# A change to a kernel

A Trainium2 kernel in raw Bass. Each change is traced through the code before it is run; then its result is given, and at the end why.

## The reference

~~~python
import numpy as np
import jax
import jax.numpy as jnp
def _softmax(x, axis=-1):
    return jax.nn.softmax(x, axis=axis)
def _gelu(x):
    return jax.nn.gelu(x, approximate=True)
def _silu(x):
    return jax.nn.silu(x)
def _sigmoid(x):
    return jax.nn.sigmoid(x)
def _layernorm(x, axis=-1, eps=1e-05):
    m = jnp.mean(x, axis=axis, keepdims=True)
    v = jnp.var(x, axis=axis, keepdims=True)
    return (x - m) / jnp.sqrt(v + eps)
def _scatter_add(tgt, idx, src, axis=0):
    return tgt.at[idx].add(src)
def _segment_sum(src, seg, n):
    return jax.ops.segment_sum(src, seg, n)
kernel_name = 'mk_seq_postln_d1_jaxref_r8_235fc1'
def setup_inputs(seed: int=0):
    np.random.seed(seed)
    _w = jnp.asarray
    def _L0_attn_setup():
        import jax, jax.numpy as jnp
        import numpy as np
        B, N, D, H = (4, 256, 128, 8)
        HD = D // H
        TEMPER = 1.0
        LN_EPS = 1e-05
        def _leaky(x):
            return jnp.where(x > 0, x, 0.01 * x)
        key = jax.random.key(seed)
        ks = jax.random.split(key, 6)
        return {'h': jax.random.normal(ks[0], (B, N, D), dtype=jnp.float32), 'Wl': jax.random.normal(ks[1], (D, D), dtype=jnp.float32) * D ** (-0.5), 'Wr': jax.random.normal(ks[2], (D, D), dtype=jnp.float32) * D ** (-0.5), 'att_l': jax.random.normal(ks[3], (1, HD), dtype=jnp.float32) * HD ** (-0.5), 'att_r': jax.random.normal(ks[4], (1, HD), dtype=jnp.float32) * HD ** (-0.5), 'Wf': jax.random.normal(ks[5], (D, D), dtype=jnp.float32) * D ** (-0.5), 'ln_gamma': jnp.ones((D,), dtype=jnp.float32), 'ln_beta': jnp.zeros((D,), dtype=jnp.float32)}
    _L0_attn_in = _L0_attn_setup()
    def _L0_ffn_setup():
        import jax, jax.numpy as jnp
        import numpy as np
        D_MODEL = 128
        D_HIDDEN = 512
        NUM_BANKS = 16
        NUM_SELECTED = 2
        key = jax.random.key(seed)
        ks = jax.random.split(key, 7)
        s = 0.02
        return {'tensor': jax.random.normal(ks[0], (4, 128, D_MODEL), dtype=jnp.float32), 'Wr': jax.random.normal(ks[1], (D_MODEL, NUM_BANKS), dtype=jnp.float32) * s, 'br': jnp.zeros((NUM_BANKS,), dtype=jnp.float32), 'W1': jax.random.normal(ks[2], (NUM_BANKS, D_MODEL, D_HIDDEN), dtype=jnp.float32) * s, 'b1': jnp.zeros((NUM_BANKS, D_HIDDEN), dtype=jnp.float32), 'W2': jax.random.normal(ks[3], (NUM_BANKS, D_HIDDEN, D_MODEL), dtype=jnp.float32) * s, 'b2': jnp.zeros((NUM_BANKS, D_MODEL), dtype=jnp.float32)}
    _L0_ffn_in = _L0_ffn_setup()
    _d = {'L0_attn_h': _L0_attn_in['h'], 'L0_attn_Wl': _L0_attn_in['Wl'], 'L0_attn_Wr': _L0_attn_in['Wr'], 'L0_attn_att_l': _L0_attn_in['att_l'], 'L0_attn_att_r': _L0_attn_in['att_r'], 'L0_attn_Wf': _L0_attn_in['Wf'], 'L0_attn_ln_gamma': _L0_attn_in['ln_gamma'], 'L0_attn_ln_beta': _L0_attn_in['ln_beta'], 'L0_ffn_Wr': _L0_ffn_in['Wr'], 'L0_ffn_br': _L0_ffn_in['br'], 'L0_ffn_W1': _L0_ffn_in['W1'], 'L0_ffn_b1': _L0_ffn_in['b1'], 'L0_ffn_W2': _L0_ffn_in['W2'], 'L0_ffn_b2': _L0_ffn_in['b2']}
    _x0 = _d['L0_attn_h']
    _d['L0_attn_h'] = jax.random.normal(jax.random.fold_in(jax.random.key(seed), 1), (8, 256, 128), dtype=_x0.dtype)
    del _x0
    return _d
def reference(L0_attn_h, L0_attn_Wl, L0_attn_Wr, L0_attn_att_l, L0_attn_att_r, L0_attn_Wf, L0_attn_ln_gamma, L0_attn_ln_beta, L0_ffn_Wr, L0_ffn_br, L0_ffn_W1, L0_ffn_b1, L0_ffn_W2, L0_ffn_b2):
    def _L0_attn_ref(h, Wl, Wr, att_l, att_r, Wf, ln_gamma, ln_beta):
        import jax, jax.numpy as jnp
        import numpy as np
        B, N, D, H = (4, 256, 128, 8)
        HD = D // H
        TEMPER = 1.0
        LN_EPS = 1e-05
        def _leaky(x):
            return jnp.where(x > 0, x, 0.01 * x)
        b, n, d = h.shape
        fl = (h @ Wl.T).reshape(b, n, H, HD).transpose(0, 2, 1, 3)
        fr = (h @ Wr.T).reshape(b, n, H, HD).transpose(0, 2, 1, 3)
        sl = jnp.einsum('bhnd,d->bhn', _leaky(fl), att_l[0])
        sr = jnp.einsum('bhnd,d->bhn', _leaky(fr), att_r[0])
        score = (sl[:, :, :, None] + sr[:, :, None, :]) / TEMPER
        p = jax.nn.softmax(score, axis=-1)
        ctx = jnp.einsum('bhnm,bhmd->bhnd', p, fr)
        h_sa = ctx.transpose(0, 2, 1, 3).reshape(b, n, d)
        fh = h_sa @ Wf.T
        y = h + fh
        mu = jnp.mean(y, axis=-1, keepdims=True)
        var = jnp.mean(jnp.square(y - mu), axis=-1, keepdims=True)
        return (y - mu) * jax.lax.rsqrt(var + LN_EPS) * ln_gamma + ln_beta
    def _L0_ffn_ref(tensor, Wr, br, W1, b1, W2, b2):
        import jax, jax.numpy as jnp
        import numpy as np
        D_MODEL = 128
        D_HIDDEN = 512
        NUM_BANKS = 16
        NUM_SELECTED = 2
        logits = jnp.einsum('bsd,de->bse', tensor, Wr) + br
        probs = jax.nn.softmax(logits, axis=-1)
        topv, topi = jax.lax.top_k(probs, NUM_SELECTED)
        gate = jnp.sum(jax.nn.one_hot(topi, NUM_BANKS, dtype=tensor.dtype) * topv[..., None], axis=-2)
        h = jax.nn.relu(jnp.einsum('bsd,edh->bseh', tensor, W1) + b1)
        y = jnp.einsum('bseh,ehm->bsem', h, W2) + b2
        out = jnp.einsum('bse,bsem->bsm', gate, y)
        return out
    x = L0_attn_h
    x = _layernorm(x + _L0_attn_ref(x, L0_attn_Wl, L0_attn_Wr, L0_attn_att_l, L0_attn_att_r, L0_attn_Wf, L0_attn_ln_gamma, L0_attn_ln_beta), axis=-1)
    x = _layernorm(x + _L0_ffn_ref(x, L0_ffn_Wr, L0_ffn_br, L0_ffn_W1, L0_ffn_b1, L0_ffn_W2, L0_ffn_b2), axis=-1)
    return x
_drawn_inputs = setup_inputs
def setup_inputs(seed=0):
    import zlib
    import numpy as np
    out = dict(_drawn_inputs(seed))
    spreads = {'L0_attn_ln_gamma': (1.0, 0.2),
     'L0_attn_ln_beta': (0.0, 0.1),
     'L0_ffn_br': (0.0, 0.619),
     'L0_ffn_b1': (0.0, 0.8),
     'L0_ffn_b2': (0.0, 0.625)}
    factors = {'L0_attn_Wl': 8.0,
     'L0_attn_att_l': 8.0,
     'L0_ffn_Wr': 3.81,
     'L0_ffn_W1': 7.143,
     'L0_ffn_W2': 5.526}
    for name, (base, spread) in spreads.items():
        noise = np.random.default_rng([zlib.crc32(name.encode()), seed]).standard_normal(out[name].shape)
        drawn = base * np.exp(spread * noise) if base else spread * noise
        out[name] = jnp.asarray(drawn.astype(out[name].dtype))
    for name, factor in factors.items():
        out[name] = (out[name] * factor).astype(out[name].dtype)
    return out
~~~

## The kernel

This version passes the check below. Parts that the changes do not touch are left out, as marked.

~~~python
import numpy as np
import concourse.bass as bass
from concourse import mybir
from contextlib import ExitStack
P = 128
B, N, D = 8, 256, 128
H, HD = 8, 16
E, F = 16, 512
TOK = B * N
NT = TOK // P
NCH = 4
TC = NT // NCH
CW = TC * P
FC = F // P
K2 = 2
# ... lines 16 to 24 stand in the diff
          ("turn", 12.46), ("mix", 15.87), ("norm1", 19.86), ("norm2", 22.79), ("turn_x1", 24.56),
          ("logits", 28.31), ("rank", 28.74), ("dispatch0", 31.76), ("dispatch1", 33.76), ("dispatch2", 35.76),
          ("dispatch3", 37.76))
STARTS = (0, 6.12, 14.12, 22.12)
ORDER = [(j, name) for _, j, name in sorted((STARTS[j] + at, j, name) for name, at in STAGES for j in range(NCH))]
def columns(widths):
    at, out = 0, {}
    for name, w in widths:
        out[name] = (at, at + w)
        at += w
    return out, at
# ... lines 36 to 43 stand in the diff
    def put(name, a):
        where, (lo, hi) = (c0, CCOLS0[name]) if name in CCOLS0 else (c, CCOLS[name])
        where[:, lo:hi] = a
    p = np.arange(P)[:, None]
    e = np.arange(E)
    put("same_head", p // HD == np.arange(D)[None] // HD)
    put("head_of", p // HD == np.arange(H)[None])
    put("head_first", p == HD * np.arange(H)[None])
    put("ident", p == np.arange(P)[None])
    put("before", p < np.arange(P)[None])
# ... lines 54 to 66 stand in the diff
    f32, bf16, f16 = mybir.dt.float32, mybir.dt.bfloat16, mybir.dt.float16
    i32, u32 = mybir.dt.int32, mybir.dt.uint32
    ALU, ACT, AX = mybir.AluOpType, mybir.ActivationFunctionType, mybir.AxisListType.X
    ctx = ExitStack()
    with ctx:
        def sb(name, shape, dt=f32):
            return ctx.enter_context(nc.sbuf_tensor(name, shape, dt))
        def sem(name):
            return ctx.enter_context(nc.semaphore(name))
        par0, par, con0, con = sb("par0", [P, PW0]), sb("par", [P, PW]), sb("con0", [P, CWID0]), sb("con", [P, CWID])
        views = {}
        for t, cols in ((par0, PCOLS0), (par, PCOLS), (con0, CCOLS0), (con, CCOLS)):
            for name, (lo, hi) in cols.items():
                views[name] = t[:, lo:hi]
        h_sb = sb("h_sb", [P, NT, D])
        ht_sb = sb("ht_sb", [D, TOK])
# ... lines 83 to 87 left out
        ones_bf = sb("ones_bf", [P, P], bf16)
# ... lines 89 to 91 left out
        h_beta = sb("h_beta", [P, NT, D])
        gates = sb("gates", [P, 2, NT, E])
# ... lines 94 to 119 left out
        x1_rows = sb("x1_rows", [P, NT, W])
        x1t = sb("x1t", [D, 2, CW])
        lg = sb("lg", [P, NT, E])
        top = sb("top", [P, NT, 8])
        topi = sb("topi", [P, NT, 8], u32)
        pick = sb("pick", [P, NT, K2, E])
        both = sb("both", [P, NT, E], bf16)
        exin = sb("exin", [P, NT, E + 1])
        exo = sb("exo", [P, NT, E + 1])
        esum = sb("esum", [P, NT])
        g12 = sb("g12", [P, NT, K2])
# ... lines 131 to 138 stand in the diff
        endt = sb("endt", [P, E])
# ... lines 140 to 147 stand in the diff
        bank = sb("bank", [1, Q + DEPTH], i32)
        dst = sb("dst", [P, Q], i32)
        xg = sb("xg", [P, DEPTH, W])
# ... lines 151 to 158 stand in the diff
        x1 = x1_rows[:, :, 0:D]
        ya, yb, res = h_sb, ht_sb[:, :].rearrange("p (t d) -> p t d", d=D), h_beta
        bk = [ctx.enter_context(nc.psum_tensor(f"bank{i}", [P, 512], f32)) for i in range(8)]
        ps_fr, ps_fl, ps_sr, ps_row, ps_g, ps_mix, ps_rt = bk[0:2], bk[2], bk[3], bk[4], bk[5], bk[6], bk[7]
        ps_sl, ps_stat = ps_row[:, 0:32], ps_row[:, 32:64]
        ps_lg, ps_rank, ps_count = ps_rt[:, 0:64], ps_rt[:, 128:208], ps_rt[:, 192:208]
        ps_tiles, ps_byq, ps_gt, ps_bias = bk[3], bk[2], bk[1], bk[2:4]
        ps_h, ps_x, ps_y = (bk[0:2], bk[2:4]), (bk[4], bk[7]), bk[5:7]
        par0_in, par_in, con0_in, con_in = sem("par0_in"), sem("par_in"), sem("con0_in"), sem("con_in")
        h_in = [sem(f"h_in{j}") for j in range(NCH)]
        ht_in = [sem(f"ht_in{j}") for j in range(NCH)]
# ... lines 170 to 177 stand in the diff
        sr_ready, negmax_ready, col_ready, csumd_ready = (
            sem("sr_ready"), sem("negmax_ready"), sem("col_ready"), sem("csumd_ready"))
        sl_ready, g_ready, g_copied = sem("sl_ready"), sem("g_ready"), sem("g_copied")
        d1_ready, row_ready = sem("d1_ready"), sem("row_ready")
        scale_ready, scale_t_ready, scale_t_copied = sem("scale_ready"), sem("scale_t_ready"), sem("scale_t_copied")
        fh_ready, y_ready = sem("fh_ready"), sem("y_ready")
        mv_ready = [sem(f"mv_ready{n}") for n in range(3)]
        rstd_ready = [sem(f"rstd_ready{n}") for n in range(3)]
        centred, x1_low, x1_high = sem("centred"), sem("x1_low"), sem("x1_high")
        x1t_ready, x1t_copied = sem("x1t_ready"), sem("x1t_copied")
# ... lines 188 to 195 stand in the diff
            sem("gates_ready"), sem("gates_turned"), sem("gates_t_ready"), sem("bias_ready"), sem("base_ready"))
        x_in = [sem(f"x_in{k}") for k in range(DEPTH)]
        scattered = [sem(f"scattered{k}") for k in range(DEPTH)]
        xt_done, xt_copied, dst_ready = sem("xt_done"), sem("xt_copied"), sem("dst_ready")
        w1_ready, up_low, up_high = sem("w1_ready"), sem("up_low"), sem("up_high")
        relu_dve, relu_act = sem("relu_dve"), sem("relu_act")
        down_done, yo_ready = sem("down_done"), sem("yo_ready")
        ya_in = [sem(f"ya_in{j}") for j in range(NCH)]
        yb_in = [sem(f"yb_in{j}") for j in range(NCH)]
        y1_scaled, y2_added, y1_added, res_ready, last_halves, out_done = (
            sem("y1_scaled"), sem("y2_added"), sem("y1_added"), sem("res_ready"), sem("last_halves"), sem("out_done"))
# ... lines 207 to 209 left out
        yb_v = y_rows[0:TOK, :].rearrange("(b p u) d -> p b (u d)", p=P, u=2)
        ya_v = y_rows[TOK:2 * TOK, :].rearrange("(b p u) d -> p b (u d)", p=P, u=2)
# ... lines 212 to 217 left out
        def loop(engine, step):
            full = Q // DEPTH
            for k in range(DEPTH):
                step(k, k, 0)
            with engine.Fori(1, full) as i:
                for k in range(DEPTH):
                    step(DEPTH * i + k, k, i)
            for q in range(DEPTH * full, Q):
                step(q, q % DEPTH, full)
# ... lines 227 to 233 left out
        def _(sp):
            sp.dma_start(par0[:, :], first_params[:, :]).then_inc(par0_in, 16)
            for j in range(NCH):
                sp.dma_start(ht_sb[:, j * CW:(j + 1) * CW], h_t[:, j * CW:(j + 1) * CW]).then_inc(ht_in[j], 16)
            for j in range(NCH):
                sp.dma_start(by_batch(h_sb, j), h_v[:, 2 * j:2 * j + 2, :]).then_inc(h_in[j], 16)
            for e in range(0, E, 4):
                sp.dma_start(w1_sb[:, e * F:(e + 4) * F], w1[:, e * F:(e + 4) * F]).then_inc(w_in, 16)
                sp.dma_start(w2_sb[:, e * F:(e + 4) * F], w2[:, e * F:(e + 4) * F]).then_inc(w_in, 16)
            sp.dma_start(b1_sb[:, :], b1[:, :]).then_inc(b_in, 16)
            sp.wait_ge(b2_cleared, 1)
# ... lines 245 to 260 stand in the diff
                sp.dma_start(xg[:, k, :], x_rows[bass.ds(at, P), :]).then_inc(x_in[k], 16)
            loop(sp, fetch)
            for k in range(DEPTH):
                sp.wait_ge(scattered[k], 16 * len(range(k, Q, DEPTH)))
            for j in range(NCH):
                sp.dma_start(by_batch(ya, j), ya_v[:, 2 * j:2 * j + 2, :]).then_inc(ya_in[j], 16)
                sp.dma_start(by_batch(yb, j), yb_v[:, 2 * j:2 * j + 2, :]).then_inc(yb_in[j], 16)
            for j in range(NCH):
                sp.wait_ge(res_ready, j + 1)
                if j >= NCH - 2:
                    sp.wait_ge(last_halves, j - NCH + 3)
                sp.dma_start(out_v[:, 2 * j:2 * j + 2, :], by_batch(res, j)).then_inc(out_done, 16)
            sp.wait_ge(out_done, 16 * NCH)
        @block.scalar
        def _(act):
# ... lines 276 to 289 left out
            def factors(j):
# ... lines 291 to 294 left out
                for b in range(2):
                    nc.scalar.activation(col[:, s, b * N:(b + 1) * N], ps_sr[:, b * N:(b + 1) * N], ACT.Exp,
                                         bias=stat[:, j, b:b + 1],
                                         accum_out=stat[:, j, 2 + b:3 + b]).then_inc(col_ready, 1)
# ... lines 299 to 319 left out
            def turn_x1(j):
                act.wait_ge(x1t_ready, j + 1)
                nc.scalar.activation(x1t[:, j % 2, :], ps_rt[:, :], ACT.Copy).then_inc(x1t_copied, 1)
            def rank(j):
                act.wait_ge(exin_ready, j + 1)
# ... lines 325 to 335 stand in the diff
                e = act.snap(held[k % 2], min_val=0, max_val=E - 1)
                nc.scalar.activation(w1_now[:, k % 2, :], w1_sb[:, bass.ds(e * F, F)], ACT.Copy).then_inc(w1_ready, 1)
            def relu_high(q, k):
                act.wait_ge(up_high, q + 1)
                if not known(q) or q >= 2:
                    act.wait_ge(down_done, q - 1)
                for c in range(FC // 2, FC):
                    ins = nc.scalar.activation(hid[:, k % 2, c, :],
                                               ps_h[k % 2][1][:, (c % 2) * P:(c % 2 + 1) * P], ACT.Relu,
                                               bias=by_q[:, c, bass.ds(q, 1)])
# ... lines 346 to 350 left out
            def step(q, k, i):
                if not known(q) or q + 1 < Q:
# ... lines 353 to 365 left out
        def _(pool):
            links = [0]
            def link(ins):
                links[0] += 1
                ins.then_inc(pool_link, 1)
                pool.wait_ge(pool_link, links[0])
# ... lines 372 to 381 stand in the diff
                if n == 0:
                    nc.gpsimd.tensor_tensor(rstd[:, n, j, :], ve[:, n, j, :], views["minus_half"],
                                            ALU.pow).then_inc(rstd_ready[n], 1)
                    return
                link(nc.gpsimd.tensor_tensor(rstd[:, n, j, :], ve[:, n, j, :], views["minus_half"], ALU.pow))
                nc.gpsimd.tensor_tensor(shift[:, n, j, :], negmean[:, n, j, :], rstd[:, n, j, :],
                                        ALU.mult).then_inc(rstd_ready[n], 1)
            def project(j):
                s = j % 2
                pool.wait_ge(pos_l_ready, j + 1)
                nc.gpsimd.tensor_tensor(leaky_l[:, s, :], leaky_l[:, s, :], neg_l[:, s, :],
                                        ALU.subtract).then_inc(leaky_l_ready, 1)
# ... lines 394 to 397 left out
                nc.gpsimd.tensor_tensor(h_beta[:, tiles(j), :], h_sb[:, tiles(j), :],
                                        views["beta"].unsqueeze(1).to_broadcast([P, TC, D]),
                                        ALU.add).then_inc(hbeta_ready, 1)
# ... lines 401 to 404 left out
            def dispatch(t):
                def scatter(j):
                    if t == 0:
                        pool.wait_ge(x1_low, j + 1)
# ... lines 409 to 414 stand in the diff
                                                     bass.IndirectOffsetOnAxis(ap=slot[:, k:k + 1], axis=0),
                                                     x1_rows[:, TC * j + t, :], None).then_inc(dispatched, 16)
                return scatter
            in_order(project=project, mix=mix, norm1=norm1, dispatch0=dispatch(0), dispatch1=dispatch(1),
                     dispatch2=dispatch(2), dispatch3=dispatch(3))
            for q in range(Q):
                pool.wait_ge(yo_ready, q + 1)
                nc.gpsimd.indirect_dma_start(y_rows[:, :], bass.IndirectOffsetOnAxis(ap=dst[:, q:q + 1], axis=0),
                                             yo[:, q % DEPTH, :], None).then_inc(scattered[q % DEPTH], 16)
            def add_y1(j):
                pool.wait_ge(y1_scaled, j + 1)
                pool.wait_ge(y2_added, j + 1)
                nc.gpsimd.tensor_tensor(ya[:, tiles(j), :], ya[:, tiles(j), :], yb[:, tiles(j), :],
                                        ALU.add).then_inc(y1_added, 1)
# ... lines 429 to 435 left out
        def _(dve):
            links = [0]
            def link(ins):
                links[0] += 1
                ins.then_inc(dve_link, 1)
                dve.wait_ge(dve_link, links[0])
            dve.wait_ge(par0_in, 16)
            dve.wait_ge(con0_in, 16)
            nc.vector.tensor_scalar(att_r_blk[:, :], views["same_head"], views["att_r"], None, ALU.mult)
            nc.vector.tensor_scalar(att_l_blk[:, :], views["head_of"], views["att_l"], None,
                                    ALU.mult).then_inc(blocks_ready, 1)
            def project(j):
# ... lines 448 to 451 left out
                if j == 0:
                    dve.wait_ge(con_in, 16)
                    nc.vector.tensor_copy(before_bf[:, :], views["before"]).then_inc(before_ready, 1)
# ... lines 455 to 458 left out
            def factors(j):
                s = j % 2
                for b in range(2):
                    dve.wait_ge(col_ready, 2 * j + b + 1)
                    ins = nc.vector.scalar_tensor_tensor(junk[:, b, :], col[:, s, b * N:(b + 1) * N], 1.0,
                                                         ps_fr[s][:, b * N:(b + 1) * N], ALU.mult, ALU.mult,
                                                         accum_out=csum[:, j, b:b + 1])
                link(ins)
                if j >= 2:
                    dve.wait_ge(g_ready, j - 1)
                nc.vector.tensor_tensor(csumd[:, s, :, :], views["head_of"].unsqueeze(1).to_broadcast([D, 2, H]),
                                        csum[:, j, :].unsqueeze(2).to_broadcast([D, 2, H]), ALU.mult)
                nc.vector.tensor_tensor(statd[:, s, :, :], views["head_first"].unsqueeze(1).to_broadcast([D, 4, H]),
                                        stat[:, j, :].unsqueeze(2).to_broadcast([D, 4, H]),
                                        ALU.mult).then_inc(csumd_ready, 1)
# ... lines 474 to 477 left out
            def weigh(j):
# ... lines 479 to 484 left out
                nc.vector.tensor_tensor(quad(d1[:, :]), quad(d0[:, :]), negr, ALU.subtract).then_inc(d1_ready, 1)
            def scales(j):
# ... lines 487 to 491 left out
                nc.vector.tensor_tensor(scale[:, s, :, :].rearrange("p t h -> p (t h)"), row[:, :], rden[:, :],
                                        ALU.mult).then_inc(scale_ready, 1)
            def moments(n, x, j):
# ... lines 495 to 500 left out
                if n:
                    nc.vector.tensor_scalar(negmean[:, n, j, :], mv[:, n, j, :, 0], -1.0, None, ALU.mult)
                nc.vector.tensor_scalar(ve[:, n, j, :], mv[:, n, j, :, 1], LN_EPS, None,
                                        ALU.add).then_inc(mv_ready[n], 1)
            def mix(j):
                dve.wait_ge(h_in[j], 16)
                dve.wait_ge(fh_ready, j + 1)
                nc.vector.tensor_tensor(x1[:, tiles(j), :], by_tile(ps_mix), h_sb[:, tiles(j), :],
                                        ALU.add).then_inc(y_ready, 1)
# ... lines 510 to 513 left out
                for t in range(TC):
                    ins = nc.vector.scalar_tensor_tensor(x1[:, TC * j + t, :], x1[:, TC * j + t, :],
                                                         mv[:, 0, j, t, 0:1], views["gamma"], ALU.subtract, ALU.mult)
                ins.then_inc(centred, 1)
            def norm1(j):
# ... lines 519 to 521 left out
                for t in range(TC):
                    ins = nc.vector.scalar_tensor_tensor(x1[:, TC * j + t, :], x1[:, TC * j + t, :],
                                                         rstd[:, 0, j, t:t + 1], h_beta[:, TC * j + t, :],
                                                         ALU.mult, ALU.add)
                link(ins)
                moments(1, x1, j)
            def norm2(j):
                dve.wait_ge(rstd_ready[1], j + 1)
                for t in range(TC // 2):
                    ins = nc.vector.tensor_scalar(x1[:, TC * j + t, :], x1[:, TC * j + t, :], mv[:, 1, j, t, 0:1],
                                                  rstd[:, 1, j, t:t + 1], ALU.subtract, ALU.mult)
                ins.then_inc(x1_low, 1)
            def logits(j):
                T = tiles(j)
                dve.wait_ge(lg_ready, j + 1)
                link(nc.vector.tensor_tensor(lg[:, T, :], ps_lg.rearrange("p (t e) -> p t e", t=TC),
                                             views["gate_b"].unsqueeze(1).to_broadcast([P, TC, E]), ALU.add))
                for t in range(TC * j, TC * (j + 1)):
                    ins = nc.vector.max(top[:, t, :], lg[:, t, :])
                link(ins)
                for t in range(TC * j, TC * (j + 1)):
                    ins = nc.vector.max_index(topi[:, t, :], top[:, t, :], lg[:, t, :])
                link(ins)
                link(nc.vector.tensor_tensor(
                    pick[:, T, :, :], views["iota_e"].unsqueeze(1).unsqueeze(1).to_broadcast([P, TC, K2, E]),
                    topi[:, T, 0:K2].unsqueeze(3).to_broadcast([P, TC, K2, E]), ALU.is_equal))
                nc.vector.tensor_tensor(both[:, T, :], pick[:, T, 0, :], pick[:, T, 1, :],
                                        ALU.add).then_inc(both_ready, 1)
                nc.vector.tensor_tensor(exin[:, T, 0:E], lg[:, T, :], top[:, T, 0:1].to_broadcast([P, TC, E]),
                                        ALU.subtract)
                nc.vector.tensor_tensor(exin[:, T, E:E + 1], top[:, T, 1:2], top[:, T, 0:1],
                                        ALU.subtract).then_inc(exin_ready, 1)
                nc.vector.tensor_copy(x1_rows[:, T, D + 1:D + 2], topi[:, T, 0:1])
            def rank(j):
                T = tiles(j)
                T2 = slice(TC * K2 * j, TC * K2 * (j + 1))
                dve.wait_ge(rank_ready, j + 1)
                nc.vector.tensor_tensor(
                    rsel[:, :, :, :], pick[:, T, :, :],
                    ps_rank[:, 0:TC * E].rearrange("p (t e) -> p t e", t=TC).unsqueeze(2)
                    .to_broadcast([P, TC, K2, E]), ALU.mult).then_inc(rank_read, 1)
                dve.wait_ge(rank_read, j + 1)
                ranks = rankf[:, j % 2, :]
                link(nc.vector.tensor_reduce(ranks, rsel[:, :, :, :].rearrange("p t k e -> p (t k) e"), AX, ALU.add))
                nc.vector.scalar_tensor_tensor(slot[:, T2].rearrange("p (t k) -> p t k", k=K2), topi[:, T, 0:K2],
# ... lines 567 to 574 stand in the diff
                link(nc.vector.tensor_reduce(esum[:, T], exo[:, T, 0:E], AX, ALU.add))
                link(nc.vector.reciprocal(g12[:, T, 0], esum[:, T]))
                link(nc.vector.tensor_tensor(g12[:, T, 1], exo[:, T, E], g12[:, T, 0], ALU.mult))
            in_order(project=project, scores=scores, factors=factors, weigh=weigh, scales=scales, mix=mix, norm1=norm1,
                     norm2=norm2, logits=logits, rank=rank)
            link(nc.vector.tensor_reduce(ntl[:, :], by_bank(cmp), AX, ALU.add))
# ... lines 581 to 600 stand in the diff
            link(nc.vector.tensor_tensor(gates[:, 0, :, :], pick[:, :, 0, :],
                                         g12[:, :, 0:1].to_broadcast([P, NT, E]), ALU.mult))
            link(nc.vector.tensor_tensor(gates[:, 1, :, :], pick[:, :, 1, :],
                                         g12[:, :, 1:2].to_broadcast([P, NT, E]), ALU.mult))
            nc.vector.tensor_tensor(gates[:, 0, :, :], gates[:, 0, :, :], gates[:, 1, :, :],
                                    ALU.add).then_inc(gates_ready, 1)
# ... lines 607 to 612 left out
            def relu_low(q, k, c):
                if c == 0:
                    dve.wait_ge(up_low, q + 1)
                nc.vector.tensor_scalar(hid[:, k % 2, c, :], ps_h[k % 2][0][:, c * P:(c + 1) * P],
                                        by_q[:, c, bass.ds(q, 1)], 0.0, ALU.add, ALU.max).then_inc(relu_dve, 1)
            def copy_y(q, k, i):
                dve.wait_ge(down_done, q + 1)
                if not known(q) or q >= DEPTH:
                    dve.wait_ge(scattered[k], 16 * i)
                nc.vector.tensor_copy(yo[:, k, :], ps_y[k % 2][:, 0:D]).then_inc(yo_ready, 1)
# ... lines 623 to 639 stand in the diff
            relu_low(0, 0, 0)
# ... lines 641 to 646 stand in the diff
                    copy_xt(q + 2, k + 2)
                more = not known(q) or q + 1 < Q
                n = 2 if not known(q) or q + 2 < Q else 1
                if k % 2:
                    index_parts(q + 1, (k + 1) % DEPTH, n)
                if more:
                    relu_low(q + 1, k + 1, 0)
                if k % 2:
                    index_rows(q + 1, (k + 1) % DEPTH, n)
# ... lines 656 to 663 stand in the diff
                nc.vector.tensor_tensor(base[:, tiles(j), :], by_tile(ps_bias[j % 2]), x1[:, tiles(j), :],
                                        ALU.add).then_inc(base_ready, 1)
            def add_y2(j):
                dve.wait_ge(yb_in[j], 16)
                for t in range(TC * j, TC * (j + 1)):
                    ins = nc.vector.scalar_tensor_tensor(yb[:, t, :], yb[:, t, :], g12[:, t, 1:2], base[:, t, :],
                                                         ALU.mult, ALU.add)
# ... lines 671 to 681 left out
            for j in range(NCH - 2, NCH):
                dve.wait_ge(rstd_ready[2], j + 1)
                for t in range(TC // 2):
                    ins = nc.vector.tensor_scalar(res[:, TC * j + t, :], ya[:, TC * j + t, :], mv[:, 2, j, t, 0:1],
                                                  rstd[:, 2, j, t:t + 1], ALU.subtract, ALU.mult)
                ins.then_inc(last_halves, 1)
        @block.tensor
        def _(pe):
            ident = views["ident"]
            def project(j):
# ... lines 692 to 698 left out
                nc.tensor.matmul(ps_fr[s][:, :], views["wr_t"], rows, start=True, stop=True).then_inc(fr_ready, 1)
                if j:
                    pe.wait_ge(pos_l_ready, j)
                nc.tensor.matmul(ps_fl[:, :], views["wl_t"], rows, start=True, stop=True).then_inc(fl_ready, 1)
# ... lines 703 to 710 left out
            def weigh(j):
# ... lines 712 to 725 left out
                for b in range(2):
                    ins = nc.tensor.matmul(ps_g[0:H, b * D:(b + 1) * D], csumd[:, s, b, :], views["wf_t"],
                                           start=True, stop=True)
                ins.then_inc(g_ready, 1)
            def turn(j):
# ... lines 731 to 736 left out
                for t in range(TC):
                    ins = nc.tensor.transpose(ps_mix[0:H, t * P:(t + 1) * P], scale[:, s, t, :], ident)
# ... lines 739 to 747 left out
            def turn_x1(j):
# ... lines 749 to 752 left out
                for t in range(TC):
                    ins = nc.tensor.transpose(ps_rt[:, t * P:(t + 1) * P], x1[:, TC * j + t, :], ident)
                ins.then_inc(x1t_ready, 1)
            def logits(j):
                pe.wait_ge(x1t_copied, j + 1)
                for t in range(TC):
                    ins = nc.tensor.matmul(ps_lg[:, E * t:E * (t + 1)], x1t[:, j % 2, t * P:(t + 1) * P],
                                           views["gate_w"], start=True, stop=True)
                ins.then_inc(lg_ready, 1)
            def rank(j):
# ... lines 763 to 773 stand in the diff
                ins.then_inc(rank_ready, 1)
            in_order(project=project, scores=scores, weigh=weigh, turn=turn, mix=mix, turn_x1=turn_x1, logits=logits,
                     rank=rank)
            pe.wait_ge(row_bank_ready, 1)
# ... lines 778 to 784 stand in the diff
            for c in range(FC + 1):
                which = b1_sb[:, c * P:(c + 1) * P] if c < FC else views["bank_no"][0:E, :]
                ins = nc.tensor.matmul(ps_byq[:, c * Q:(c + 1) * Q], which, bank_hot[:, :], start=True, stop=True)
            ins.then_inc(by_q_summed, 1)
            pe.wait_ge(gates_ready, 1)
            for j in range(NCH):
                ins = nc.tensor.transpose(ps_gt[0:TC * E, j * P:(j + 1) * P],
                                          gates[:, 0, tiles(j), :].rearrange("p t e -> p (t e)"), ident)
            ins.then_inc(gates_turned, 1)
            held = [pe.alloc_register(f"pe_bank{k}") for k in range(2)]
            def turn_x(q, k, i):
                pe.wait_ge(x_in[k % DEPTH], 16 * (i + 1))
                nc.tensor.transpose(ps_x[k % 2][:, 0:P], xg[:, k % DEPTH, 0:D], ident).then_inc(xt_done, 1)
            def up(q, k):
                pe.wait_ge(xt_copied, q + 1)
                pe.wait_ge(w1_ready, q + 1)
                for c in range(FC):
# ... lines 802 to 807 left out
            def down(q, k):
                e = pe.snap(held[k % 2], min_val=0, max_val=E - 1)
                pe.wait_ge(relu_dve, 2 * (q + 1))
                for c in range(FC):
                    if c == FC // 2:
                        pe.wait_ge(relu_act, q + 1)
                    ins = nc.tensor.matmul(ps_y[k % 2][:, 0:D], hid[:, k % 2, c, :],
                                           w2_sb[:, bass.ds(e * F + c * P, P)], start=c == 0, stop=c == FC - 1)
# ... lines 816 to 821 left out
            def step(q, k, i):
                if not known(q) or q + 2 < Q:
                    turn_x(q + 2, k + 2, i + (k + 2) // DEPTH)
                if not known(q) or q + 1 < Q:
                    up(q + 1, k + 1)
                pe.reg_load(held[k % 2], bank[0:1, bass.ds(q, 1)])
# ... lines 828 to 835 left out
def kernel(L0_attn_h, L0_attn_Wl, L0_attn_Wr, L0_attn_att_l, L0_attn_att_r, L0_attn_Wf, L0_attn_ln_gamma,
# ... lines 837 to 839 left out
    a = [np.asarray(x) for x in (L0_attn_h, L0_attn_Wl, L0_attn_Wr, L0_attn_att_l, L0_attn_att_r, L0_attn_Wf,
# ... lines 841 to 843 left out
    def rows(v):
        return np.broadcast_to(v.reshape(1, -1), (P, v.size))
    c0, c = shape_constants()
    ins = {
        "h": h,
        "h_t": h.reshape(B, P, 2, D).transpose(3, 0, 2, 1).reshape(D, TOK),
        "first_params": np.concatenate([wr.T, wl.T, np.tile(att_r.reshape(-1), H)[:, None],
                                        np.tile(att_l.reshape(-1), H)[:, None]], axis=1),
# ... lines 852 to 859 left out
    ins = {k: np.ascontiguousarray(v) for k, v in ins.items()}
# ... lines 861 to 863 left out
    x_rows = nc.dram_tensor("x_rows", (XROWS, W), mybir.dt.float32, kind="Internal").ap()
# ... lines 865 to 868 left out
~~~

## The check

Each version is built for the chip and then run in the instruction-level simulator with its race detector on. The run must end, and the outputs must be finite and agree with the reference within bounds. A version can fail by a data race, a semaphore race, a deadlock, NaN or inf, wrong values, a read of memory that it has not written, or a refusal by the build. The simulator fills memory that was never written with NaN and refuses most reads of bytes that still belong to an earlier tile.

## Change 1, to the kernel above

~~~diff
--- before.py
+++ after.py
@@ -16,9 +16,8 @@
 Q = (TOK * K2 + E * (P - 1)) // P
 LN_EPS = 1e-5
 REGION = TOK + P
-REG_T = REGION // P
-XROWS = E * REGION + P
-W = D + 3
+XROWS = E * REGION
+W = D + 2
 DEPTH = 4
 YROWS = K2 * TOK + Q * P
 STAGES = (("project", 0), ("scores", 5.82), ("factors", 5.92), ("weigh", 8.96), ("scales", 10.96),
@@ -36,8 +35,8 @@
 PCOLS0, PW0 = columns([("wr_t", D), ("wl_t", D), ("att_r", 1), ("att_l", 1)])
 PCOLS, PW = columns([("wf_t", D), ("gamma", D), ("beta", D), ("gate_w", E), ("gate_b", E)])
 CCOLS0, CWID0 = columns([("same_head", D), ("head_of", H), ("head_first", H)])
-CCOLS, CWID = columns([("ident", P), ("before", P), ("token", NT), ("iota_e", E), ("bank_no", P), ("dump", Q), ("pad_row", 3),
-                       ("region", E), ("bank_before", E * E), ("tile_floor", E * E), ("tile", 1), ("start", E),
+CCOLS, CWID = columns([("ident", P), ("before", P), ("token", NT), ("iota_e", E), ("bank_no", P), ("dump", Q),
+                       ("region", E), ("bank_before", E * E), ("tile_floor", E * E), ("tile", 1), ("upturned", 1),
                        ("minus_half", TC)])
 def shape_constants():
     c0, c = np.zeros((P, CWID0), np.float32), np.zeros((P, CWID), np.float32)
@@ -54,13 +53,12 @@
     put("token", N * (np.arange(NT)[None] // 2) + 2 * p + np.arange(NT)[None] % 2)
     put("iota_e", e[None])
     put("bank_no", p)
-    put("dump", P * np.arange(Q)[None])
-    put("pad_row", np.concatenate([K2 * TOK + p, np.full_like(p, -1), np.ones_like(p)], axis=1))
+    put("dump", K2 * TOK + P * np.arange(Q)[None] + p)
+    put("upturned", 2 * P - 1 - p)
     put("region", REGION * e[None])
     put("bank_before", (e[None, :] < e[:, None]).reshape(1, -1))
-    put("tile_floor", np.broadcast_to(P * e[None, :], (E, E)).reshape(1, -1))
+    put("tile_floor", np.broadcast_to(P * e[None, :] + P, (E, E)).reshape(1, -1))
     put("tile", p)
-    put("start", REG_T * e[None] + p - E * REG_T)
     put("minus_half", -0.5)
     return c0, c
 def routed_block(nc, h, h_t, first_params, params, first_consts, consts, w1, w2, b1, b2, out, x_rows, y_rows):
@@ -131,8 +129,8 @@
         rsel = sb("rsel", [P, TC, K2, E])
         rankf = sb("rankf", [P, 2, TC * K2])
         slot = sb("slot", [P, NT * K2], i32)
-        pads_at = sb("pads_at", [1, E], i32)
         pad_rows = sb("pad_rows", [P, W])
+        row_end = sb("row_end", [P, E])
         ntl = sb("ntl", [P, E])
         cmp = sb("cmp", [P, E * E])
         off = sb("off", [P, E])
@@ -140,8 +138,11 @@
         past = sb("past", [P, E])
         within = sb("within", [P, E])
         start = sb("start_", [P, E])
-        junk_e = sb("junk_e", [P, 2, E])
-        row_bank = sb("row_bank", [P, 2])
+        junk_e = sb("junk_e", [P, 3, E])
+        left = sb("left", [P, E])
+        row_bank = sb("row_bank", [P, 3])
+        filled = sb("filled", [P, Q])
+        dump_at = sb("dump_at", [P, Q])
         bank_hot = sb("bank_hot", [E, Q])
         by_q = sb("by_q", [P, FC + 1, Q])
         tile_row = sb("tile_row", [1, Q], i32)
@@ -151,8 +152,9 @@
         xt = sb("xt", [D, 2, P])
         yo = sb("yo", [P, DEPTH, D])
         first = sb("first", [P, 2])
-        dump = sb("dump_", [P, 2])
         row_no = sb("row_no", [P, 2])
+        row_in = sb("row_in", [P, 2])
+        tags = xg[:, :, D:W]
         w1_now = leaky_r
         hid = leaky_l[:, :, :].rearrange("p k (c t) -> p k c t", c=FC)
         base = h_beta
@@ -170,8 +172,8 @@
         w_in, b_in, b2_cleared = sem("w_in"), sem("b_in"), sem("b2_cleared")
         ones_ready, blocks_ready, before_ready = sem("ones_ready"), sem("blocks_ready"), sem("before_ready")
         hbeta_ready, tags_ready = sem("hbeta_ready"), sem("tags_ready")
-        dve_link, pool_link, parts_link, row_no_link = (
-            sem("dve_link"), sem("pool_link"), sem("parts_link"), sem("row_no_link"))
+        dve_link, pool_link, parts_link, row_no_link, row_in_link = (
+            sem("dve_link"), sem("pool_link"), sem("parts_link"), sem("row_no_link"), sem("row_in_link"))
         fr_ready, fl_ready = sem("fr_ready"), sem("fl_ready")
         low_r_ready, pos_l_ready = sem("low_r_ready"), sem("pos_l_ready")
         leaky_r_ready, leaky_l_ready = sem("leaky_r_ready"), sem("leaky_l_ready")
@@ -188,8 +190,8 @@
         lg_ready, both_ready, rank_ready, rank_read = (
             sem("lg_ready"), sem("both_ready"), sem("rank_ready"), sem("rank_read"))
         exin_ready, exo_ready = sem("exin_ready"), sem("exo_ready")
-        slot_ready, dispatched, pads_at_ready, pads_ready, pads_out = (
-            sem("slot_ready"), sem("dispatched"), sem("pads_at_ready"), sem("pads_ready"), sem("pads_out"))
+        slot_ready, dispatched, pads_ready, pads_out = (
+            sem("slot_ready"), sem("dispatched"), sem("pads_ready"), sem("pads_out"))
         row_bank_ready, tiles_turned, tiles_ready = sem("row_bank_ready"), sem("tiles_turned"), sem("tiles_ready")
         bank_hot_ready, by_q_summed, by_q_ready = sem("bank_hot_ready"), sem("by_q_summed"), sem("by_q_ready")
         gates_ready, gates_turned, gates_t_ready, bias_ready, base_ready = (
@@ -245,16 +247,12 @@
             for t in range(TC):
                 sp.dma_start(b2_sb[E * t:E * (t + 1), t, :], b2[:, :]).then_inc(b_in, 16)
             sp.wait_ge(pads_ready, 1)
-            sp.dma_start(x_rows[E * REGION:E * REGION + P, :], pad_rows[:, :]).then_inc(pads_out, 16)
-            sp.wait_ge(pads_at_ready, 1)
-            for e in range(0, E, 2):
-                at = sp.value_load(pads_at[0:1, e:e + 1], min_val=e * REGION, max_val=e * REGION + TOK)
-                sp.dma_start(x_rows[bass.ds(at, P), :], pad_rows[:, :]).then_inc(pads_out, 16)
+            sp.dma_start(x_rows.rearrange("(e r) w -> r e w", r=REGION)[0:P, :, :],
+                         pad_rows[:, :].unsqueeze(1).to_broadcast([P, E, W])).then_inc(pads_out, 16)
             sp.wait_ge(tiles_ready, 1)
             sp.wait_ge(dispatched, 16 * NT * K2)
-            sp.wait_ge(pads_out, 16 * (E + 1))
             def fetch(q, k, i):
-                at = sp.value_load(tile_row[0:1, bass.ds(q, 1)], min_val=0, max_val=E * REGION)
+                at = sp.value_load(tile_row[0:1, bass.ds(q, 1)], min_val=0, max_val=E * REGION - P)
                 if not known(q) or q >= DEPTH:
                     sp.wait_ge(xt_done, q - DEPTH + 1)
                     sp.wait_ge(dst_ready, q - DEPTH + 1)
@@ -325,11 +323,6 @@
                 nc.scalar.activation(exo[:, tiles(j), :], exin[:, tiles(j), :], ACT.Exp).then_inc(exo_ready, 1)
             in_order(project=project, factors=factors, weigh=weigh, scales=scales, turn=turn, norm2=norm2,
                      turn_x1=turn_x1, rank=rank)
-            act.wait_ge(pads_ready, 1)
-            act.wait_ge(pads_at_ready, 1)
-            for e in range(1, E, 2):
-                at = act.value_load(pads_at[0:1, e:e + 1], min_val=e * REGION, max_val=e * REGION + TOK)
-                act.dma_start(x_rows[bass.ds(at, P), :], pad_rows[:, :]).then_inc(pads_out, 16)
             held = [act.alloc_register(f"act_bank{k}") for k in range(2)]
             def load_w1(q, k):
                 act.reg_load(held[k % 2], bank[0:1, bass.ds(q, 1)])
@@ -372,10 +365,8 @@
             nc.gpsimd.memset(ones[:, :], 1.0)
             nc.gpsimd.memset(ones_bf[:, :], 1.0).then_inc(ones_ready, 1)
             nc.gpsimd.memset(b2_sb[:, :, :], 0.0).then_inc(b2_cleared, 1)
-            nc.gpsimd.memset(pad_rows[:, 0:D], 0.0)
-            nc.gpsimd.memset(x1_rows[:, :, D + 2:D + 3], 0.0)
+            nc.gpsimd.memset(pad_rows[:, :], 0.0).then_inc(pads_ready, 1)
             pool.wait_ge(con_in, 16)
-            nc.gpsimd.tensor_copy(pad_rows[:, D:W], views["pad_row"]).then_inc(pads_ready, 1)
             nc.gpsimd.tensor_copy(x1_rows[:, :, D:D + 1], views["token"].unsqueeze(2)).then_inc(tags_ready, 1)
             def rsqrt(n, j):
                 pool.wait_ge(mv_ready[n], j + 1)
@@ -409,6 +400,8 @@
                         pool.wait_ge(x1_high, j + 1)
                         pool.wait_ge(tags_ready, 1)
                         pool.wait_ge(slot_ready, j + 1)
+                        if j == 0:
+                            pool.wait_ge(pads_out, 16)
                     for c in range(K2):
                         k = K2 * (TC * j + t) + c
                         nc.gpsimd.indirect_dma_start(x_rows[:, :],
@@ -567,8 +560,7 @@
                                                float(REGION), ranks.rearrange("p (t k) -> p t k", k=K2),
                                                ALU.mult, ALU.add).then_inc(slot_ready, 1)
                 if j == NCH - 1:
-                    nc.vector.tensor_tensor(pads_at[:, :], ps_count[0:1, :], views["region"][0:1, :],
-                                            ALU.add).then_inc(pads_at_ready, 1)
+                    nc.vector.tensor_tensor(row_end[:, :], ps_count, views["region"], ALU.add)
                     link(nc.vector.tensor_tensor(by_bank(cmp), by_bank(views["tile_floor"]),
                                                  ps_count.unsqueeze(2).to_broadcast([P, E, E]), ALU.is_lt))
                 dve.wait_ge(exo_ready, j + 1)
@@ -581,20 +573,27 @@
             link(nc.vector.tensor_tensor(by_bank(cmp), by_bank(views["bank_before"]),
                                          ntl[:, :].unsqueeze(1).to_broadcast([P, E, E]), ALU.mult))
             link(nc.vector.tensor_reduce(off[:, :], by_bank(cmp), AX, ALU.add))
-            nc.vector.tensor_scalar(start[:, :], off[:, :], -1.0, None, ALU.mult)
+            nc.vector.tensor_scalar(left[:, :], off[:, :], views["tile"], float(P), ALU.subtract, ALU.mult)
             link(nc.vector.tensor_tensor(endt[:, :], off[:, :], ntl[:, :], ALU.add))
-            nc.vector.tensor_tensor(start[:, :], start[:, :], views["start"], ALU.add)
+            nc.vector.tensor_tensor(left[:, :], left[:, :], ps_count, ALU.add)
             link(nc.vector.tensor_scalar(past[:, :], endt[:, :], views["tile"], None, ALU.is_le))
+            nc.vector.scalar_tensor_tensor(start[:, :], left[:, :], 2.0 * P, left[:, :], ALU.min, ALU.subtract)
             link(nc.vector.scalar_tensor_tensor(within[:, :], off[:, :], views["tile"], past[:, :], ALU.is_le,
                                                 ALU.subtract))
+            link(nc.vector.tensor_tensor(start[:, :], start[:, :], row_end[:, :], ALU.add))
+            nc.vector.scalar_tensor_tensor(junk_e[:, 2, :], left[:, :], 2.0 * P, within[:, :], ALU.min, ALU.mult,
+                                           accum_out=row_bank[:, 2:3])
             nc.vector.scalar_tensor_tensor(junk_e[:, 0, :], start[:, :], 1.0, within[:, :], ALU.mult, ALU.mult,
                                            accum_out=row_bank[:, 0:1])
             nc.vector.scalar_tensor_tensor(junk_e[:, 1, :], views["iota_e"], 1.0, within[:, :], ALU.mult, ALU.mult,
                                            accum_out=row_bank[:, 1:2]).then_inc(row_bank_ready, 1)
             dve.wait_ge(tiles_turned, 1)
-            nc.vector.tensor_scalar(tile_row[:, :], ps_tiles[0:1, 0:Q], float(E * REG_T), float(P), ALU.add, ALU.mult)
+            nc.vector.tensor_copy(tile_row[:, :], ps_tiles[0:1, 0:Q])
             nc.vector.tensor_copy(bank[:, 0:Q], ps_tiles[0:1, Q:2 * Q]).then_inc(tiles_ready, 1)
             nc.vector.tensor_copy(bank_hot[:, :], ps_tiles[0:E, 2 * Q:3 * Q]).then_inc(bank_hot_ready, 1)
+            link(nc.vector.tensor_scalar(filled[:, :], ps_tiles[:, 3 * Q + P:4 * Q + P], views["upturned"], None, ALU.is_gt))
+            link(nc.vector.tensor_tensor(dump_at[:, :], filled[:, :], views["dump"], ALU.mult))
+            nc.vector.tensor_tensor(dump_at[:, :], views["dump"], dump_at[:, :], ALU.subtract)
             dve.wait_ge(by_q_summed, 1)
             nc.vector.tensor_copy(by_q[:, :, :].rearrange("p c q -> p (c q)"),
                                   ps_byq[:, 0:(FC + 1) * Q]).then_inc(by_q_ready, 1)
@@ -623,17 +622,19 @@
             def index_parts(q, k, n=2):
                 if not known(q) or q:
                     dve.wait_ge(dst_ready, q)
-                tag = xg[:, k:k + n, :]
-                nc.vector.tensor_tensor(first[:, 0:n], tag[:, :, D + 1], by_q[:, FC, bass.ds(q, n)], ALU.is_equal)
-                nc.vector.tensor_tensor(dump[:, 0:n], tag[:, :, D + 2], views["dump"][:, bass.ds(q, n)],
-                                        ALU.mult).then_inc(parts_link, n)
+                nc.vector.tensor_tensor(first[:, 0:n], tags[:, k:k + n, 1], by_q[:, FC, bass.ds(q, n)],
+                                        ALU.is_equal).then_inc(parts_link, n)
             def index_rows(q, k, n=2):
                 dve.wait_ge(parts_link, q + n)
-                nc.vector.scalar_tensor_tensor(row_no[:, 0:n], first[:, 0:n], float(TOK), xg[:, k:k + n, D],
+                nc.vector.scalar_tensor_tensor(row_no[:, 0:n], first[:, 0:n], float(TOK), tags[:, k:k + n, 0],
                                                ALU.mult, ALU.add).then_inc(row_no_link, n)
+            def index_in(q, k, n=2):
+                dve.wait_ge(row_no_link, q + n)
+                nc.vector.tensor_tensor(row_in[:, 0:n], row_no[:, 0:n], filled[:, bass.ds(q, n)],
+                                        ALU.mult).then_inc(row_in_link, n)
             def index(q, k, n=2):
-                dve.wait_ge(row_no_link, q + n)
-                nc.vector.tensor_tensor(dst[:, bass.ds(q, n)], row_no[:, 0:n], dump[:, 0:n],
+                dve.wait_ge(row_in_link, q + n)
+                nc.vector.tensor_tensor(dst[:, bass.ds(q, n)], row_in[:, 0:n], dump_at[:, bass.ds(q, n)],
                                         ALU.add).then_inc(dst_ready, n)
             copy_xt(0, 0)
             copy_xt(1, 1)
@@ -641,6 +642,7 @@
             relu_low(0, 0, 1)
             index_parts(0, 0)
             index_rows(0, 0)
+            index_in(0, 0)
             index(0, 0)
             def step(q, k, i):
                 if not known(q) or q + 2 < Q:
@@ -656,8 +658,10 @@
                 if more:
                     relu_low(q + 1, k + 1, 1)
                 if k % 2:
+                    index_in(q + 1, (k + 1) % DEPTH, n)
+                copy_y(q, k, i)
+                if k % 2:
                     index(q + 1, (k + 1) % DEPTH, n)
-                copy_y(q, k, i)
             loop(dve, step)
             for j in range(NCH):
                 dve.wait_ge(bias_ready, j + 1)
@@ -763,11 +767,13 @@
                 if j == 0:
                     pe.wait_ge(before_ready, 1)
                 pe.wait_ge(both_ready, j + 1)
+                nc.tensor.matmul(ps_rank[:, 0:E * (TC + 1)], ones_bf[:, :], ones_bf[:, 0:E * (TC + 1)], start=True,
+                                 stop=False, skip_group_check=True)
                 for t in range(TC * (j + 1)):
                     lo = max(t - TC * j + 1, 0)
                     nc.tensor.matmul(ps_rank[:, E * lo:E * (TC + 1)], ones_bf[:, :],
                                      both[:, t, :].unsqueeze(1).to_broadcast([P, TC + 1 - lo, E]),
-                                     start=t == 0, stop=False, skip_group_check=True)
+                                     start=False, stop=False, skip_group_check=True)
                 for t in range(TC):
                     ins = nc.tensor.matmul(ps_rank[:, E * t:E * (t + 1)], before_bf[:, :], both[:, TC * j + t, :],
                                            start=False, stop=t == TC - 1, skip_group_check=True)
@@ -778,7 +784,9 @@
             for c in range(2):
                 ins = nc.tensor.matmul(ps_tiles[0:1, c * Q:(c + 1) * Q], row_bank[:, c:c + 1], ident[:, 0:Q],
                                        start=True, stop=True)
-            ins = nc.tensor.transpose(ps_tiles[0:E, 2 * Q:2 * Q + P], within[:, :], ident)
+            nc.tensor.transpose(ps_tiles[0:E, 2 * Q:2 * Q + P], within[:, :], ident)
+            ins = nc.tensor.matmul(ps_tiles[:, 3 * Q + P:4 * Q + P], row_bank[:, 2:3].to_broadcast([P, P]),
+                                   ident[:, 0:Q], start=True, stop=True)
             ins.then_inc(tiles_turned, 1)
             pe.wait_ge(b_in, 16 * (1 + TC))
             pe.wait_ge(bank_hot_ready, 1)
~~~

### Trace

1. Hunks in order.
 - Constants: `XROWS = E * REGION`, `W = D + 2`, `REG_T` gone.
 - Columns: `pad_row` and `start` removed, `upturned` added; `dump` and `tile_floor` changed. `region` stays `REGION * e`.
 - Buffers: `pads_at` and `dump` out; `row_end`, `left`, `filled`, `dump_at`, `row_in` in; `junk_e` and `row_bank` get 3 columns; `tags` is a view of `xg`. Semaphore `row_in_link` in, `pads_at_ready` out.
 - SP: one DMA writes the first 128 rows of each region. The per-bank pad DMAs on SP and ACT and the `pads_out` wait go; `fetch` max becomes `E * REGION - P`.
 - Pool: `pad_rows` all zero; dispatch waits `pads_out` once.
 - DVE rank: `row_end = ps_count + region`. Tail: `left`, new `start`, third accumulation, `filled`, `dump_at`.
 - DVE loop: `index_in` added, `index` moved behind `copy_y`.
 - PE: a ones matmul opens `ps_rank`; an extra broadcast matmul goes into `ps_tiles`.

2. Numbers: TOK 2048, REGION 2176, Q = 6128 // 128 = 47, XROWS 34816, TC 4.

3. Opening matmul. `ones_bf[:, 0:80]` lies inside [128, 128]. The product of 128 ones adds exactly 128 to `ps_rank` columns 0:80. With `start=True` the has_written bits of the bank are cleared and then set on those columns, and later matmuls with `start=False` add, as the Trainium skill's PSUM page states. `ps_count` is `ps_rt[:, 192:208]`, that is `ps_rank` columns 64:80, so it holds 128 + count. A rank is 128 + n. The wait on `ones_ready` is in unprinted lines.

4. Slots. `slot = topi * 2176 + 128 + n`. With n from 0 to 2047 the row inside a region runs 128 to 2175, within the region. Data of bank e with count c occupies [2176e + 128, 2176e + 128 + c). Pads occupy [2176e, 2176e + 128).

5. Pad DMA. Destination is `[P, E, W]` in DRAM, source is a broadcast of `pad_rows`; the partition is dim 0 of the source, and each destination element is named once. Do the pads race with the scatters or the fetch? They touch disjoint rows from the scatters, Pool waits `pads_out` 16 before its first scatter, and SP waits `dispatched` 16*NT*K2 before the fetch. The removed SP wait is covered through that chain.

6. Tile counts. `tile_floor` is 128i + 128, compared with 128 + count: true for 128i < count, giving ceil(count/128) tiles. Correct.

7. Tail order on DVE. `left` = (off - p)*128, then `link(endt)`; `left += ps_count`, then `link(past)`; `start` reads `left`; `link(within)`; `start += row_end`, linked. `row_end` was written in rank(3), followed by links. All reads follow a wait on a later completion of the same strict FIFO engine. Each of these ops has at most one PSUM tensor input.

8. Does bank 7 stay intact until `left` reads `ps_count`? `ps_x[1]` is bk[7], but PE reaches `turn_x` only after `gates_ready`, which DVE raises later. It closes.

9. Value of `start`. Take bank 0, count 250, off 0. Tile p = 0: left = 0 + 378 = 378; min(378, 256) - 378 = -122; row_end = 128 + 250 = 378; start = 256. Tile p = 1: left = -128 + 378 = 250; min gives 250 - 250 = 0; start = 378.

10. Where should those windows lie? Data is rows 128 to 377. Tile 0 is rows 128 to 255, so it ends at 256. Tile 1's last 122 tokens are rows 256 to 377, so they end at 378. `start` is therefore the exclusive end of the window, not its beginning.

11. Which end does `filled` expect? `filled[p, q]` is min(left, 256) > 255 - p. For tile 1, 250 > 255 - p gives p >= 6: the last 122 partitions are real. That fits a window of rows 250 to 377, which begins at 378 - 128. The bound `max_val=E * REGION - P` fits the same reading.

12. Is 128 subtracted anywhere between? `row_bank[:, 0:1]` accumulates `start * within` with factor 1. PE multiplies it by `ident`. `nc.vector.tensor_copy(tile_row[:, :], ps_tiles[0:1, 0:Q])` has no offset. `fetch` reads `x_rows[bass.ds(at, P), :]` at that value. `region` is `REGION * e` without `- P`. No printed line takes it away.

13. Effect: tile 0 loads rows 256 to 383, tile 1 loads rows 378 to 505. Rows from 378 to 2175 of region 0 are written by neither the pads (0 to 127) nor the scatters (128 to 377). `x_rows` is an Internal DRAM tensor of this kernel. So the second fetch already reads bytes that nothing wrote. The last used tile of every non-empty bank always lands at `row_end`, so this does not depend on timing or on the draw, except that a nearly full last bank would also break the register bound or leave the tensor.

14. What follows the read: tags in `xg[:, k, D:W]` would be NaN, `row_in = row_no * filled` would stay NaN even where `filled` is 0, and `dst` would be a converted NaN for the scatter. NaN is thus a consequence of the unwritten read.

15. Unused tiles: `within` is zero, so start 0 and `filled` 0 everywhere (0 > 255 - p is false); they load pads and go to dump rows. Correct.

16. `ps_tiles` columns: 0:94, 94:222, and 269:316 for the new one, inside 512. The broadcast stationary gives row_bank[q, 2] on all partitions, as wanted. `dump_at` is dump where unfilled, else 0; two links order its steps.

17. Loop. `index(q + 1)` now comes after `copy_y(q)`. Pool scatter q reads `dst` column q, written in an earlier step, and scatter q + 1 waits for a later `copy_y`. At q = 1, dst_ready is 2 and `fetch(4)` needs 1; at q = 3, dst_ready is 4 and `fetch(6)` needs 3. No cycle. `row_in` is rewritten only after `index_parts` waits `dst_ready`.

18. Ranking. Synchronisation and shapes close where printed. The missing `- P` in the window start is certain on every schedule, and its first visible effect should be the fetch of never-written rows of `x_rows`. A report of NaN further on is the next candidate; wrong values alone are unlikely because NaN would arrive first. The forecast is a failure by a read of unwritten memory.

Verdict before the run: it reads memory that it has not written, or goes out of bounds (chance of passing: 6 in 100).

### Result

The version produced NaN or inf.

~~~text
NonfiniteError: x_rows has 7800 nan elements, 46.875%
~~~

## Trying a fix

Step 12 found this: nothing subtracts `P`, so `fetch` starts at the window's end. The message's 7800 of `x_rows` is 60 rows of `W` = 130 within one 128-row fetch, 46.875%. Only `row_end` uses `region` in print, so its constant can carry the missing `- P`.

~~~diff
--- before.py
+++ after.py
@@ -56,5 +56,5 @@
     put("dump", K2 * TOK + P * np.arange(Q)[None] + p)
     put("upturned", 2 * P - 1 - p)
-    put("region", REGION * e[None])
+    put("region", REGION * e[None] - P)
     put("bank_before", (e[None, :] < e[:, None]).reshape(1, -1))
     put("tile_floor", np.broadcast_to(P * e[None, :] + P, (E, E)).reshape(1, -1))
~~~

A full tile p of a bank now starts at 128 + 128p within its region, and the last one at count, so each window ends with its own data and holds only pads or scattered rows. The largest start is `E * REGION - P`, the register bound; unused tiles keep start 0. The slots use `float(REGION)` and do not move. The risk left is the reordered index chain, whose waits close, or an unprinted user of `region`. Chance of passing: 88 in 100.

The patched version passed the check.

The pass confirms that windows moved back by `P` hold only written rows and yield right values; the patched version was not run on a chip. The patch cures the fault, adds no order and gives up nothing of the change. The same `- P` could stand in the line that computes `row_end`. That no left-out line reads `views["region"]` was not printed; the pass speaks against one that matters. The reordered index chain was not tested alone.

## Why change 1 failed

The deciding rule is arithmetic in the code: a read of P rows that must end just before a given row has to begin P rows before that row. Before the change, windows began at tile boundaries and the per-bank pad DMAs wrote the P rows just past each bank's last token, so a partly filled last tile met only written rows. The change dropped both.

A chip would be harmed too (not run): each bank's first 128 data rows, or all of them if it has fewer, are never fetched, and stale DRAM rows are taken instead. The NaN fill is the simulator's.

The trace in hindsight. The forecast was right about the event, a fetch of unwritten `x_rows` rows; the checker reports it as NaN in that tensor. Steps 9 to 12 decided it and hold.

Step 13 dates the first bad read too late in "So the second fetch already reads bytes that nothing wrote": in its own example, count 250, the first fetch takes rows 256 to 383, and rows 378 to 383, six of them, are unwritten. The 60 unwritten rows of 128 in the message fit such a next-to-last window. Step 18 expected "A report of NaN further on" as the next candidate; the NaN was reported on `x_rows` itself.

Step 3 left the wait on `ones_ready` to unprinted lines, and the patched version's pass leaves no sign that it is missing. The same pass shows that no hidden line removed the 128.

To carry over. When a change shifts ranks and counts by a constant, recompute one bank's first, next-to-last and last windows, and check whether the computed address is a window's beginning or its end.
